# A change to a kernel

A Trainium2 kernel in raw Bass. Each change is traced through the code before it is run; then its result is given, and at the end why.

## The inputs

From the reference program:

~~~python
kernel_name = 'mk_adj_preln_d1_adj_r2_369c6d'
~~~

The reference program's inputs, by name, type and shape:

~~~text
x: float32 [64, 128, 128]
adj: float32 [64, 128, 128]
L0_gnn_w_se: float32 [3, 128]
L0_gnn_b_se: float32 [3]
L0_gnn_conv1_w: float32 [128, 128, 1]
L0_gnn_bn1_g: float32 [128]
L0_gnn_bn1_b: float32 [128]
L0_gnn_bn1_m: float32 [128]
L0_gnn_bn1_v: float32 [128]
L0_gnn_conv2_w: float32 [128, 128, 17]
L0_gnn_bn2_g: float32 [128]
L0_gnn_bn2_b: float32 [128]
L0_gnn_bn2_m: float32 [128]
L0_gnn_bn2_v: float32 [128]
L0_gnn_w_msg: float32 [128, 128]
L0_gnn_b_msg: float32 [128]
L0_gnn_w_ih: float32 [384, 256]
L0_gnn_b_ih: float32 [384]
L0_gnn_w_hh: float32 [384, 128]
L0_gnn_b_hh: float32 [384]
~~~

## The kernel

This version passes the check below. Parts that the changes do not touch are left out, as marked.

~~~python
from contextlib import ExitStack
import concourse.bass as bass
from concourse import mybir
F32 = mybir.dt.float32
F32R = mybir.dt.float32r
ALU = mybir.AluOpType
ACT = mybir.ActivationFunctionType
P = 128
NB = 64
GB = 8
CB = 4
NCH = GB // CB
NG = NB // GB
CW = CB * P
GW = GB * P
TAPS = 17
EPS = 1e-5
CPAD, UPAD, VPAD = P + 8, P // 2 + 4, P // 4 + 4
HALF, QUART = P // 2, P // 4
ORDER = "bac"
LEN1 = {"a": (TAPS + 1) // 2, "b": (TAPS + 1) // 2, "c": TAPS // 2}
def sub_taps():
    at, out = 0, []
    for u in ORDER:
        for v in ORDER:
            n = LEN1[u] // 2 if v == "c" else (LEN1[u] + 1) // 2
            out.append((at, n))
            at += n
    return out, at
SUBS, NT = sub_taps()
CONV1, MSG = NT, NT + 1
def IH(gate, part):
    return NT + 2 + 2 * gate + part
def HH(gate):
    return NT + 8 + gate
SE = NT + 11
NBLK = NT + 12
R, Z, N = 0, 1, 2
Z_BANK = (6, 2)
S_ROWS = (0, 32, 64)
SK = 67
(G1, G2, B1, B2, M1, M2, V1, V2, BIR, BIZ, BIN, BHR, BHZ, BHN,
 SC1, SC2, C1B, C2B, HR, HZ, HN, T1) = range(22)
def gnn_kernel(nc, x, adj, w_se, b_se, conv1_w, bn1_g, bn1_b, bn1_m, bn1_v, conv2_w, bn2_g, bn2_b,
               bn2_m, bn2_v, w_msg, b_msg, w_ih, b_ih, w_hh, b_hh, out):
    ctx = ExitStack()
    with ctx:
        def sb(name, shape, dt=F32):
            return ctx.enter_context(nc.sbuf_tensor(name, shape, dt))
        def sem(name):
            return ctx.enter_context(nc.semaphore(name))
        ident = sb("ident", [P, P])
        par = sb("par", [P, 24])
        se_b = sb("se_b", [SK, 1])
# ... lines 55 to 82 left out
        left = sb("left", [SK, GB, P])
        right = sb("right", [SK, GB, P])
# ... lines 85 to 91 left out
        def cut(width, which):
            a = spans[which]
            spans[which] += width
            assert spans[which] <= 9216
            return scratch[:, a:a + width]
# ... lines 97 to 99 left out
        w1_raw, msg_raw, se_raw = cut(P, 0), cut(P, 0), cut(P, 0)
# ... lines 101 to 108 left out
        gr = [cut(CW, 1) for _ in range(NCH)]
        gz = [cut(CW, 1) for _ in range(NCH)]
        gw = [cut(CW, 1) for _ in range(NCH)]
        bank = [ctx.enter_context(nc.psum_tensor(f"bank{i}", [P, CW], F32)) for i in range(8)]
        w1_landed, w_landed, se_landed, c2_landed = (
            sem("w1_landed"), sem("w_landed"), sem("se_landed"), sem("c2_landed"))
        bn_landed, gb_landed, bm_landed = sem("bn_landed"), sem("gb_landed"), sem("bm_landed")
        x_landed = [sem(f"x_landed{c}") for c in range(NCH)]
        xres_landed = [sem(f"xres_landed{c}") for c in range(NCH)]
        mask_landed = sem("mask_landed")
        out_stored = [sem(f"out_stored{c}") for c in range(NCH)]
        pool_set, pool_par, ident_ready = sem("pool_set"), sem("pool_par"), sem("ident_ready")
        pads_set, bias_set, w1_scaled, f1_ac, f1_b, fs_b, fs_ac = (
            sem("pads_set"), sem("bias_set"), sem("w1_scaled"), sem("f1_ac"), sem("f1_b"), sem("fs_b"),
            sem("fs_ac"))
        wt_ps, wt_hi_ready, wt_lo_ready = sem("wt_ps"), sem("wt_hi_ready"), sem("wt_lo_ready")
# ... lines 125 to 128 left out
        conv1_ps, c_ready, u_ready, t_ready, v_hi_ready, v_lob_ready, v_loac_ready = (
            sem("conv1_ps"), sem("c_ready"), sem("u_ready"), sem("t_ready"), sem("v_hi_ready"),
            sem("v_lob_ready"), sem("v_loac_ready"))
        conv2_ps, mbs_ready, m_ready, p_ready, y_ready, xc_hi_ready, xc_lo_ready = (
            sem("conv2_ps"), sem("mbs_ready"), sem("m_ready"), sem("p_ready"), sem("y_ready"),
            sem("xc_hi_ready"), sem("xc_lo_ready"))
        s_ps, s_ready, sq_ready, dist_ps, e_ready, a_ready = (
            sem("s_ps"), sem("s_ready"), sem("sq_ready"), sem("dist_ps"),
            sem("e_ready"), sem("a_ready"))
        at_ps, at_ready, msg_ps, msg_sum_ready, msg_ready = (
            sem("at_ps"), sem("at_ready"), sem("msg_ps"), sem("msg_sum_ready"), sem("msg_ready"))
        nmp_ps, n_hi_ready, n_lo_ready = sem("nmp_ps"), sem("n_hi_ready"), sem("n_lo_ready")
        ghn_ps, r_ps, gin_ps, z_ps, ghn_ready, r_ready, z_ready = (
            sem("ghn_ps"), sem("r_ps"), sem("gin_ps"), sem("z_ps"), sem("ghn_ready"), sem("r_ready"),
# ... lines 143 to 149 left out
        def tap1(u, k):
            return f1["a" if u == "b" and k >= LEN1["c"] else u][:, k, :]
        def tap2(u, v, k):
            if v == "b" and 2 * k + 1 < LEN1[u]:
                return fs[u][:, k, :]
            return tap1(u, 2 * k + (v == "c"))
# ... lines 156 to 160 left out
        lots = [list(range(i, min(i + CB, NBLK))) for i in range(NT, NBLK, CB)]
        plain = len(lots)
        assert plain == 3 and lots[0][0] == CONV1
        lots[0], lots[1] = lots[1], lots[0]
        lots += [list(range(i, min(i + CB, NT))) for i in range(0, NT, CB)]
        assert len(lots) == plain + 10
        LOT_BANK = (2, 3, 4) + (7, 3, 0, 1) * 3
        def vec(a):
            return a.rearrange("(p a) -> p a", a=1)
        def v_src(q):
            u, v = ORDER[q // 3], ORDER[q % 3]
            if v != "b":
                return vt[:, 2 * (q // 3) + (v == "c"), :, :]
            return u_view(u, -1, 1 + QUART, 1)
        def u_view(u, first, count, phase):
            if u == "b":
                a = 2 * (2 * first + phase) + 1 + 4
                return cp[:, :, a:a + 4 * (count - 1) + 1:4]
            a = 2 * first + phase + 2
            return (ua if u == "a" else uc)[:, :, a:a + 2 * (count - 1) + 1:2]
        block = ctx.enter_context(nc.Block())
        @block.sync
        def _(sp):
            def load_x(g, c):
                sp.dma_start(xin[:, c], x_v[NCH * g + c]).then_inc(x_landed[c], 16)
            def load_mask(g):
                sp.dma_start(mask, adj_v[g]).then_inc(mask_landed, 16)
            for c in range(NCH):
                load_x(0, c)
            sp.dma_start(w1_raw, conv1_w.rearrange("o c k -> o (c k)")).then_inc(w1_landed, 16)
            sp.dma_start(ih_raw, w_ih.rearrange("(g p) (k c) -> p g k c", g=3, k=2)).then_inc(w_landed, 16)
            sp.dma_start(w2, conv2_w).then_inc(c2_landed, 16)
            sp.dma_start(hh_raw, w_hh.rearrange("(g p) c -> p g c", g=3)).then_inc(w_landed, 16)
            sp.dma_start(msg_raw, w_msg).then_inc(w_landed, 16)
            sp.wait_ge(pool_set, 2)
            for r in S_ROWS:
                sp.dma_start(se_raw[r:r + 3, :], w_se).then_inc(se_landed, 16)
            for r in S_ROWS:
                sp.dma_start(se_b[r:r + 3, :], vec(b_se)).then_inc(se_landed, 16)
            sp.dma_start(bm[:], b_msg.partition_broadcast(P)).then_inc(bm_landed, 16)
            sp.wait_ge(hn_ready, NCH)
            for c in range(NCH):
                load_x(1, c)
            sp.wait_ge(f1_ac, 2)
            load_mask(0)
            def body(g, ahead, ahead2):
                for c in range(NCH):
                    previous(sp, out_ready, NCH * g)
                    sp.dma_start(xres[:, c], x_v[NCH * g + c]).then_inc(xres_landed[c], 16)
                if ahead:
                    sp.wait_ge(a_ready, NCH * g + NCH)
                    load_mask(g + 1)
                if ahead2:
                    sp.wait_ge(hn_ready, NCH * g + 2 * NCH)
                    for c in range(NCH):
                        load_x(g + 2, c)
                for c in range(NCH):
                    sp.wait_ge(out_ready, NCH * g + c + 1)
                    sp.dma_start(out_v[NCH * g + c], outb[:, c]).then_inc(out_stored[c], 16)
            body(0, True, True)
            with sp.Fori(1, NG - 2) as g:
                body(g, True, True)
            body(NG - 2, True, False)
            body(NG - 1, False, False)
            for c in range(NCH):
                sp.wait_ge(out_stored[c], 16 * NG)
        @block.gpsimd
        def _(pool):
            pool.memset(se_raw, 0.0).then_inc(pool_set, 1)
            pool.memset(se_b[:], 0.0).then_inc(pool_set, 1)
            pool.memset(ident[:], 0.0).then_inc(pool_set, 1)
            pool.memset(neg_half[:], -0.5).then_inc(pool_set, 1)
            pool.memset(right[:], 0.0).then_inc(pool_set, 1)
            pool.wait_ge(pool_set, 5)
            pool.affine_select(out=ident[:], in_=ident[:], compare_op=ALU.not_equal, fill=1.0, base=0,
                               pattern=[[-1, P]], channel_multiplier=1).then_inc(ident_ready, 1)
            pool.wait_ge(ident_ready, 1)
            pool.memset(right[64:67], -0.5).then_inc(pool_set, 1)
            def ln_scale(n):
                pool.wait_ge(vpe_ready, n)
                pool.tensor_tensor(rstd[:], vpe[:], neg_half[:], ALU.pow).then_inc(rstd_ready, 1)
            def cols(i):
                return par[:, i:i + 2]
            pool.wait_ge(pool_set, 6)
            pool.wait_ge(bn_landed, 8 * 16)
            pool.tensor_scalar(cols(V1), cols(V1), EPS, None, ALU.add).then_inc(pool_par, 1)
            pool.wait_ge(pool_par, 1)
            pool.tensor_tensor(cols(SC1), cols(V1), neg_half[:, 0:2], ALU.pow).then_inc(pool_par, 1)
            pool.wait_ge(pool_par, 2)
            pool.tensor_tensor(cols(SC1), cols(SC1), cols(G1), ALU.mult).then_inc(pool_par, 1)
            ln_scale(1)
            pool.wait_ge(pool_par, 3)
            pool.tensor_tensor(cols(C1B), cols(M1), cols(SC1), ALU.mult).then_inc(pool_par, 1)
            pool.wait_ge(pool_par, 4)
            pool.tensor_tensor(cols(C1B), cols(B1), cols(C1B), ALU.subtract).then_inc(pool_par, 1)
            pool.wait_ge(f1_ac, 2)
            for u in "ac":
                h = LEN1[u] // 2
                pool.tensor_tensor(fs[u], f1[u][:, 0:2 * h:2, :], f1[u][:, 1:2 * h:2, :],
                                   ALU.add).then_inc(fs_ac, 1)
            def level1(g):
                pool.wait_ge(c_ready, NCH * g + NCH)
                previous(pool, t_ready, 6 * g)
                previous(pool, v_hi_ready, 9 * g)
                n = UPAD - 1
                pool.tensor_tensor(ua[:, :, 0:n], cp[:, :, 0:2 * n:2], cp[:, :, 1:2 * n:2],
                                   ALU.subtract).then_inc(u_ready, 1)
                pool.tensor_tensor(uc[:, :, 0:n], cp[:, :, 2:2 * n + 2:2], cp[:, :, 1:2 * n:2],
                                   ALU.subtract).then_inc(u_ready, 1)
            def v_low(g, q):
                pool.wait_ge(v_hi_ready, 9 * g + q + 1)
                pool.tensor_tensor(v_lo[:, q, :, 1:QUART + 2], v_src(q), v_hi[:, q, :, 1:QUART + 2],
                                   ALU.subtract).then_inc(v_loac_ready, 1)
            def body(g, ahead):
                level1(g)
                for q in range(3, 6):
                    v_low(g, q)
                for c in range(NCH):
                    cs = slice(c * CB, (c + 1) * CB)
                    pool.wait_ge(e_ready, NCH * g + c + 1)
                    if c == 0:
                        pool.wait_ge(mask_landed, 16 * g + 16)
                    pool.tensor_tensor(aff[:, cs, :], aff[:, cs, :], mask[:, cs, :],
                                       ALU.mult).then_inc(a_ready, 1)
                for q in range(6, 9):
                    v_low(g, q)
                if ahead:
                    ln_scale(g + 2)
                pool.wait_ge(m_ready, 6 * g + 2)
                hv = hf[:].rearrange("p (b j t) -> p b j t", j=HALF, t=2)
                previous(pool, y_ready, 2 * g)
                pool.tensor_tensor(pa, hv[:, :, :, 0], mb[:], ALU.add).then_inc(p_ready, 1)
                pool.tensor_tensor(pc, hv[:, :, :, 1], mb[:], ALU.add).then_inc(p_ready, 1)
                for c in range(NCH):
                    pool.wait_ge(cand_ready, NCH * g + c + 1)
                    previous(pool, ot_ps, NCH * g)
                    pool.tensor_tensor(gw[c], hf2[:, c * CW:(c + 1) * CW], gn[c],
                                       ALU.subtract).then_inc(diff_ready, 1)
            body(0, True)
            with pool.Fori(1, NG - 1) as g:
                body(g, True)
            body(NG - 1, False)
        @block.scalar
        def _(act):
            for i, p in ((V1, bn1_v), (V2, bn2_v), (G1, bn1_g), (G2, bn2_g), (M1, bn1_m), (M2, bn2_m),
                         (B1, bn1_b), (B2, bn2_b)):
                act.dma_start(par[:, i:i + 1], vec(p)).then_inc(bn_landed, 16)
            for i in range(3):
                act.dma_start(par[:, BIR + i:BIR + i + 1], vec(b_ih[i * P:(i + 1) * P])).then_inc(gb_landed, 16)
                act.dma_start(par[:, BHR + i:BHR + i + 1], vec(b_hh[i * P:(i + 1) * P])).then_inc(gb_landed, 16)
            def h_rows(g, c, first=False):
                cs = slice(c * CW, (c + 1) * CW)
                act.wait_ge(ht_ps, NCH * g + c + 1)
                if not first:
                    previous(act, hf2_ready, g)
                    previous(act, p_ready, 2 * g)
                    act.wait_ge(msg_ps, NCH * g)
                    act.wait_ge(h_used, NCH * (g - 1) + c + 1)
                act.activation(hf[:, cs], bank[c][:], ACT.Relu).then_inc(hf_ready, 1)
                act.activation(h_hi[:, cs], bank[c][:], ACT.Relu).then_inc(h_hi_ready, 1)
            def lot_high(n):
                lot = lots[n]
                act.wait_ge(wt_ps, n + 1)
                w, src = len(lot), bank[LOT_BANK[n]]
                if MSG in lot:
                    a = (MSG - lot[0]) * P
                    act.activation(wt_msg[:], src[:, a:a + P], ACT.Copy)
                act.activation(wt_hi[:, lot[0]:lot[0] + w, :], src[:, 0:w * P], ACT.Copy).then_inc(wt_hi_ready, 1)
            def v_high(g, q):
                u, v = ORDER[q // 3], ORDER[q % 3]
                if v != "b":
                    act.wait_ge(t_ready, 6 * g + 2 * (q // 3) + (v == "c") + 1)
                elif u != "b":
                    act.wait_ge(u_ready, 2 * g + "ac".index(u) + 1)
                else:
                    act.wait_ge(c_ready, NCH * g + NCH)
                previous(act, conv2_ps, 9 * g)
                act.activation(v_hi[:, q, :, 1:QUART + 2], v_src(q), ACT.Copy).then_inc(v_hi_ready, 1)
            def m_shared(g, u):
                act.wait_ge(conv2_ps, 9 * g + 3 * u + 1)
                previous(act, m_ready, 6 * g + 2 * u)
                src = bank[0][:, 0:GB * QUART].rearrange("p (b l) -> p b l", l=QUART)
                if u == 0:
                    act.activation(mbs[:], src, ACT.Identity, bias=par[:, C2B:C2B + 1]).then_inc(mbs_ready, 1)
                else:
                    act.activation(mbs[:], src, ACT.Copy).then_inc(mbs_ready, 1)
            def at_rows(g, c):
                act.wait_ge(at_ps, NCH * g + c + 1)
                act.activation(aff_t[:, c * CB:(c + 1) * CB, :], bank[3][:], ACT.Copy).then_inc(at_ready, 1)
            def n_high(g, c):
                act.wait_ge(nmp_ps, NCH * g + c + 1)
                act.activation(n_hi[:, c * CW:(c + 1) * CW], bank[6 + c][:], ACT.Copy).then_inc(n_hi_ready, 1)
            def squares(g, c):
                act.wait_ge(s_ps, NCH * g + c + 1)
                for dst, r in ((right, 32), (left, 64)):
                    act.activation(dst[r:r + 3, c * CB:(c + 1) * CB, :], bank[4 + c][r:r + 3, :], ACT.Square,
                                   bias=se_b[r:r + 3, 0:1]).then_inc(sq_ready, 1)
            def head(g):
                for c in range(NCH):
                    act.wait_ge(conv1_ps, NCH * g + c + 1)
                    previous(act, u_ready, 2 * g)
                    previous(act, v_lob_ready, 3 * g)
                    act.activation(cp[:, c * CB:(c + 1) * CB, 4:4 + P],
                                   bank[c][:].rearrange("p (b n) -> p b n", n=P), ACT.Relu,
                                   bias=par[:, C1B:C1B + 1]).then_inc(c_ready, 1)
                v_high(g, 0)
                squares(g, 0)
                v_high(g, 1)
                v_high(g, 2)
                squares(g, 1)
            def body(g, ahead):
                v_high(g, 3)
                for c in range(NCH):
                    act.wait_ge(msg_sum_ready, NCH * g + c + 1)
                    m = msg[:, c * CB:(c + 1) * CB, :]
                    act.activation(m, m, ACT.Relu).then_inc(msg_ready, 1)
                m_shared(g, 0)
                v_high(g, 4)
                v_high(g, 5)
                previous(act, diff_ready, NCH * g)
                act.activation(hf2[:], hf[:], ACT.Copy).then_inc(hf2_ready, 1)
                for c in range(NCH):
                    act.wait_ge(dist_ps, NCH * g + c + 1)
                    act.activation(aff[:, c * CB:(c + 1) * CB, :], bank[4 + c][:], ACT.Exp,
                                   scale=2.0).then_inc(e_ready, 1)
                for q in range(6, 9):
                    v_high(g, q)
                m_shared(g, 1)
                at_rows(g, 0)
                at_rows(g, 1)
                m_shared(g, 2)
                n_high(g, 0)
                n_high(g, 1)
                for c in range(NCH):
                    act.wait_ge(y_ready, 2 * g + 2)
                    cs = slice(c * CW, (c + 1) * CW)
                    act.activation(xc_hi[:, cs], y[:, cs], ACT.Relu).then_inc(xc_hi_ready, 1)
                for c in range(NCH):
                    previous(act, o_ready, NCH * g)
                    act.wait_ge(ghn_ps, NCH * g + c + 1)
                    act.activation(gn[c], bank[3][:], ACT.Identity, bias=par[:, HN:HN + 1],
                                   scale=0.5).then_inc(ghn_ready, 1)
                    if ahead:
                        h_rows(g + 1, c)
                    act.wait_ge(r_ps, NCH * g + c + 1)
                    act.activation(gr[c], bank[4][:], ACT.Tanh, bias=par[:, HR:HR + 1],
                                   scale=0.5).then_inc(r_ready, 1)
                    act.wait_ge(v_ready, NCH * g + c + 1)
                    act.activation(gn[c], gn[c], ACT.Tanh, bias=par[:, BIN:BIN + 1]).then_inc(cand_ready, 1)
                    act.wait_ge(z_ps, NCH * g + c + 1)
                    act.activation(gz[c], bank[Z_BANK[c]][:], ACT.Tanh, bias=par[:, HZ:HZ + 1],
                                   scale=0.5).then_inc(z_ready, 1)
                if ahead:
                    head(g + 1)
            act.wait_ge(pool_par, 3)
            act.wait_ge(c2_landed, 16)
            w2k = w2.rearrange("p c k -> p k c")
            for i, u in enumerate("ac"):
                act.activation(f1[u], w2k[:, i:TAPS:2, :], ACT.Copy, scale=par[:, SC2:SC2 + 1]).then_inc(f1_ac, 1)
            for n in range(plain):
                lot_high(n)
            for c in range(NCH):
                h_rows(0, c, first=True)
            act.wait_ge(pads_set, 8)
            act.wait_ge(bias_set, 3)
            act.wait_ge(pool_set, 6)
            act.wait_ge(pool_par, 5)
            act.wait_ge(se_landed, 6 * 16)
            head(0)
            for n in range(plain, len(lots)):
                lot_high(n)
            body(0, True)
            with act.Fori(1, NG - 1) as g:
                body(g, True)
            body(NG - 1, False)
        @block.vector
        def _(dve):
            def ln_stats(g):
                for c in range(NCH):
                    dve.wait_ge(x_landed[c], 16 * g + 16)
                    for b in range(CB):
                        last = dve.bn_stats(stats[:, c * CB + b, :], xin[:, c, b, :])
                last.then_inc(stats_ready, 1)
            def ln_moments(g):
                for b in range(GB):
                    last = dve.bn_aggr(mv[:, b, :], stats[:, b, :])
                last.then_inc(mv_ready, 1)
                dve.wait_ge(mv_ready, g + 1)
                previous(dve, rstd_ready, g)
                dve.tensor_scalar(vpe[:], mv[:, :, 1], EPS, None, ALU.add).then_inc(vpe_ready, 1)
            def ln_rows(g):
                dve.wait_ge(rstd_ready, g + 1)
                previous(dve, ht_ps, NCH * g)
                for b in range(GB):
                    c, i = b // CB, b % CB
                    last = dve.tensor_scalar(hn[:, c, i, :], xin[:, c, i, :], mv[:, b, 0:1], rstd[:, b:b + 1],
                                             ALU.subtract, ALU.mult)
                    if i == CB - 1:
                        last.then_inc(hn_ready, 1)
            def h_low(g, c):
                cs = slice(c * CW, (c + 1) * CW)
                dve.wait_ge(h_hi_ready, NCH * g + c + 1)
                dve.tensor_tensor(h_lo[:, cs], hf[:, cs], h_hi[:, cs], ALU.subtract).then_inc(h_lo_ready, 1)
            dve.memset(cp[:, :, 0:4], 0.0).then_inc(pads_set, 1)
            dve.memset(cp[:, :, 4 + P:CPAD], 0.0).then_inc(pads_set, 1)
            for v in (v_hi, v_lo):
                dve.memset(v[:, :, :, 0:1].bitcast(F32), 0.0).then_inc(pads_set, 1)
                dve.memset(v[:, :, :, QUART + 2:VPAD].bitcast(F32), 0.0).then_inc(pads_set, 1)
            dve.memset(left[:], 0.0).then_inc(pads_set, 1)
            dve.wait_ge(pads_set, 7)
            dve.memset(left[32:35], -0.5).then_inc(pads_set, 1)
            ln_stats(0)
            dve.wait_ge(stats_ready, 1)
            ln_moments(0)
            dve.wait_ge(pool_par, 3)
            dve.wait_ge(w1_landed, 16)
            dve.tensor_scalar(w1_raw, w1_raw, par[:, SC1:SC1 + 1], None, ALU.mult).then_inc(w1_scaled, 1)
            ln_rows(0)
            dve.wait_ge(gb_landed, 6 * 16)
            dve.tensor_tensor(par[:, HR:HR + 2], par[:, BIR:BIR + 2], par[:, BHR:BHR + 2],
                              ALU.add).then_inc(bias_set, 1)
            dve.tensor_scalar(par[:, HN:HN + 1], par[:, BHN:BHN + 1], 0.5, None, ALU.mult).then_inc(bias_set, 1)
            dve.wait_ge(bias_set, 2)
            dve.tensor_scalar(par[:, HR:HR + 2], par[:, HR:HR + 2], 0.5, None, ALU.mult).then_inc(bias_set, 1)
            def lot_low(n):
                lot = lots[n]
                dve.wait_ge(wt_hi_ready, n + 1)
                w = len(lot)
                bs = slice(lot[0], lot[0] + w)
                dve.tensor_tensor(wt_lo[:, bs, :], bank[LOT_BANK[n]][:, 0:w * P].rearrange("p (b c) -> p b c", c=P),
                                  wt_hi[:, bs, :], ALU.subtract).then_inc(wt_lo_ready, 1)
            def level2(g, u):
                name = ORDER[u]
                if name == "b":
                    dve.wait_ge(c_ready, NCH * g + NCH)
                else:
                    dve.wait_ge(u_ready, 2 * g + "ac".index(name) + 1)
                previous(dve, v_hi_ready, 9 * g)
                previous(dve, v_loac_ready, 6 * g)
                n = QUART + 1
                odd = u_view(name, -1, n, 1)
                dve.tensor_tensor(vt[:, 2 * u], u_view(name, -1, n, 0), odd, ALU.subtract).then_inc(t_ready, 1)
                dve.tensor_tensor(vt[:, 2 * u + 1], u_view(name, 0, n, 0), odd, ALU.subtract).then_inc(t_ready, 1)
            def join(g, u):
                dst = (mb, ma, mc)[u]
                dst = dst[:].rearrange("p b (l t) -> p b l t", t=2)
                dve.wait_ge(mbs_ready, 3 * g + u + 1)
                for t in range(2):
                    dve.wait_ge(conv2_ps, 9 * g + 3 * u + 2 + t)
                    if u == 0 and t == 0:
                        previous(dve, p_ready, 2 * g)
                    src = bank[1 + t][:, 0:GB * QUART].rearrange("p (b l) -> p b l", l=QUART)
                    dve.tensor_tensor(dst[:, :, :, t], src, mbs[:], ALU.add).then_inc(m_ready, 1)
            def join_y(g, t):
                dve.wait_ge(m_ready, 6 * g + 4 + 2 * t)
                dve.wait_ge(p_ready, 2 * g + t + 1)
                yv = y.rearrange("p (b j t) -> p b j t", j=HALF, t=2)
                dve.tensor_tensor(yv[:, :, :, t], (ma, mc)[t][:], (pa, pc)[t], ALU.add).then_inc(y_ready, 1)
            def side_rows(g, c):
                dve.wait_ge(s_ps, NCH * g + c + 1)
                for side in (left, right):
                    dve.tensor_scalar(side[0:3, c * CB:(c + 1) * CB, :],
                                      bank[4 + c][0:3, :].rearrange("p (b n) -> p b n", n=P),
                                      se_b[0:3, 0:1], None, ALU.add).then_inc(s_ready, 1)
            def v_low(g, q):
                dve.wait_ge(v_hi_ready, 9 * g + q + 1)
                dve.tensor_tensor(v_lo[:, q, :, 1:QUART + 2], v_src(q), v_hi[:, q, :, 1:QUART + 2],
                                  ALU.subtract).then_inc(v_lob_ready, 1)
            def head(g):
                level2(g, 0)
                v_low(g, 0)
                side_rows(g, 0)
                v_low(g, 1)
                v_low(g, 2)
                side_rows(g, 1)
            def body(g, ahead):
                def n_low(c):
                    cs = slice(c * CW, (c + 1) * CW)
                    dve.wait_ge(n_hi_ready, NCH * g + c + 1)
                    dve.tensor_tensor(n_lo[:, cs], bank[6 + c][:], n_hi[:, cs], ALU.subtract).then_inc(n_lo_ready, 1)
                level2(g, 1)
                for c in range(NCH):
                    dve.wait_ge(msg_ps, NCH * g + c + 1)
                    dve.tensor_tensor(msg[:, c * CB:(c + 1) * CB, :],
                                      bank[Z_BANK[c]][:].rearrange("p (b d) -> p b d", d=P),
                                      bm[:].unsqueeze(1).broadcast_to([P, CB, P]), ALU.add).then_inc(msg_sum_ready, 1)
                level2(g, 2)
                if ahead:
                    ln_stats(g + 1)
                    dve.wait_ge(stats_ready, g + 2)
                join(g, 0)
                if ahead:
                    ln_moments(g + 1)
                join(g, 1)
                if ahead:
                    ln_rows(g + 1)
                join_y(g, 0)
                n_low(0)
# ... lines 559 to 566 left out
                def reset(c):
                    dve.wait_ge(r_ready, NCH * g + c + 1)
                    dve.scalar_tensor_tensor(out=gn[c], in0=gr[c], scalar=1.0, in1=gn[c], op0=ALU.add,
                                             op1=ALU.mult).then_inc(rg_ready, 1)
                    dve.wait_ge(rg_ready, NCH * g + c + 1)
                    dve.wait_ge(gin_ps, NCH * g + c + 1)
                    dve.tensor_tensor(gn[c], bank[5][:], gn[c], ALU.add).then_inc(v_ready, 1)
                def update(c):
                    dve.wait_ge(z_ready, NCH * g + c + 1)
                    dve.wait_ge(diff_ready, NCH * g + c + 1)
                    dve.scalar_tensor_tensor(out=gw[c], in0=gz[c], scalar=1.0, in1=gw[c], op0=ALU.add,
                                             op1=ALU.mult).then_inc(zd_ready, 1)
                    dve.wait_ge(zd_ready, NCH * g + c + 1)
                    dve.scalar_tensor_tensor(out=gw[c], in0=gw[c], scalar=0.5, in1=gn[c], op0=ALU.mult,
                                             op1=ALU.add).then_inc(o_ready, 1)
                def residual(c):
                    dve.wait_ge(ot_ps, NCH * g + c + 1)
                    dve.wait_ge(xres_landed[c], 16 * g + 16)
                    previous(dve, out_stored[c], 16 * g)
                    dve.tensor_tensor(outb[:, c], bank[7][:].rearrange("p (b n) -> p b n", n=P), xres[:, c],
                                      ALU.add).then_inc(out_ready, 1)
                if ahead:
                    h_low(g + 1, 0)
# ... lines 590 to 604 left out
            n = LEN1["c"]
            dve.tensor_tensor(f1["b"][:, 0:n, :], f1["a"][:, 0:n, :], f1["c"], ALU.add).then_inc(f1_b, 1)
            dve.wait_ge(f1_b, 1)
            dve.tensor_tensor(fs["b"], f1["b"][:, 0:n:2, :], f1["b"][:, 1:n:2, :], ALU.add).then_inc(fs_b, 1)
            dve.wait_ge(se_landed, 6 * 16)
            dve.wait_ge(bm_landed, 16)
            dve.wait_ge(pads_set, 8)
            head(0)
            for n in range(plain, len(lots)):
                lot_low(n)
            body(0, True)
            with dve.Fori(1, NG - 1) as g:
                body(g, True)
            body(NG - 1, False)
        @block.tensor
        def _(pe):
            def three(dst, blk, hi, lo, start, stop):
                pe.matmul(dst, wt_hi[:, blk, :], hi, start=start, stop=False)
                pe.matmul(dst, wt_hi[:, blk, :], lo, start=False, stop=False)
                return pe.matmul(dst, wt_lo[:, blk, :], hi, start=False, stop=stop)
            def h_transpose(g, c):
                pe.wait_ge(hn_ready, NCH * g + c + 1)
                previous(pe, mbs_ready, 3 * g) if c == 0 else previous(pe, m_ready, 6 * g)
                for b in range(CB):
                    last = pe.transpose(bank[c][:, b * P:(b + 1) * P], hn[:, c, b, :], ident[:])
                last.then_inc(ht_ps, 1)
            def lot_transpose(n):
                if n > plain:
                    before = [m for m in range(n) if LOT_BANK[m] == LOT_BANK[n]]
                    if before:
                        pe.wait_ge(wt_lo_ready, before[-1] + 1)
                    else:
                        pe.wait_ge(c_ready, NCH)
                for i, blk in enumerate(lots[n]):
                    last = pe.transpose(bank[LOT_BANK[n]][:, i * P:(i + 1) * P], blocks[blk], ident[:])
                last.then_inc(wt_ps, 1)
            def sub_conv(g, q):
                at, n = SUBS[q]
                u, v = q // 3, q % 3
                if u == 0:
                    pe.wait_ge(v_lob_ready, 3 * g + q + 1)
                    if v == 2:
                        pe.wait_ge(msg_sum_ready, NCH * g + NCH)
                else:
                    pe.wait_ge(v_loac_ready, 6 * g + q - 2)
                    if v == 0:
                        previous(pe, mbs_ready, 3 * g + u)
                    else:
                        pe.wait_ge(m_ready, 6 * g + 2 * (u - 1) + v)
                dst = bank[v][:, 0:GB * QUART].rearrange("p (b l) -> p b l", l=QUART)
                for i in range(n):
                    last = three(dst, at + i, v_hi[:, q, :, i:i + QUART], v_lo[:, q, :, i:i + QUART],
                                 i == 0, i == n - 1)
                last.then_inc(conv2_ps, 1)
            def gates(g, c, ahead):
                cs = slice(c * CW, (c + 1) * CW)
                h = (h_hi[:, cs], h_lo[:, cs])
                nm = (n_hi[:, cs], n_lo[:, cs])
                xc = (xc_hi[:, cs], xc_lo[:, cs])
                pe.wait_ge(at_ready, NCH * g + NCH) if c == 0 else previous(pe, ghn_ready, NCH * g + c)
                three(bank[3][:], HH(N), *h, True, True).then_inc(ghn_ps, 1)
                pe.wait_ge(e_ready, NCH * g + NCH) if c == 0 else previous(pe, r_ready, NCH * g + c)
                three(bank[4][:], HH(R), *h, True, False)
                pe.wait_ge(m_ready, 6 * g + 6) if c else pe.wait_ge(n_lo_ready, NCH * g + 1)
                zb = bank[Z_BANK[c]][:]
                three(zb, HH(Z), *h, True, False).then_inc(h_used, 1)
                if ahead:
                    h_transpose(g + 1, c)
# ... lines 673 to 678 left out
                pe.wait_ge(xc_lo_ready, NCH * g + c + 1)
                three(bank[4][:], IH(R, 0), *xc, False, True).then_inc(r_ps, 1)
                three(bank[5][:], IH(N, 0), *xc, False, True).then_inc(gin_ps, 1)
                three(zb, IH(Z, 0), *xc, False, True).then_inc(z_ps, 1)
            def out_transpose(g, c):
                pe.wait_ge(o_ready, NCH * g + c + 1)
                if c:
                    previous(pe, out_ready, NCH * g + c)
                for b in range(CB):
                    last = pe.transpose(bank[7][:, b * P:(b + 1) * P], gw[c][:, b * P:(b + 1) * P], ident[:])
                last.then_inc(ot_ps, 1)
            def a_transpose(g, c):
                pe.wait_ge(a_ready, NCH * g + c + 1)
                previous(pe, ghn_ready, NCH * g) if c == 0 else pe.wait_ge(at_ready, NCH * g + c)
                for b in range(CB):
                    last = pe.transpose(bank[3][:, b * P:(b + 1) * P], aff[:, c * CB + b, :], ident[:])
                last.then_inc(at_ps, 1)
# ... lines 696 to 704 left out
            def head(g):
                for c in range(NCH):
                    cs = slice(c * CW, (c + 1) * CW)
                    pe.wait_ge(h_lo_ready, NCH * g + c + 1)
                    three(bank[c][:], CONV1, h_hi[:, cs], h_lo[:, cs], True, True).then_inc(conv1_ps, 1)
                for c in range(NCH):
                    cs = slice(c * CW, (c + 1) * CW)
                    previous(pe, r_ready, NCH * g) if c == 0 else previous(pe, v_ready, NCH * g)
                    dst = bank[4 + c][0:96, :]
                    pe.matmul(dst, wt_hi[:, SE, 0:96], h_hi[:, cs], start=True, stop=False)
                    pe.matmul(dst, wt_hi[:, SE, 0:96], h_lo[:, cs], start=False, stop=False)
                    pe.matmul(dst, wt_lo[:, SE, 0:96], h_hi[:, cs], start=False, stop=True).then_inc(s_ps, 1)
                for c in range(NCH):
                    previous(pe, z_ready, NCH * (g - 1) + c + 1)
                    for b in range(CB):
                        hs = slice((c * CB + b) * P, (c * CB + b + 1) * P)
                        last = pe.matmul(bank[Z_BANK[c]][:, b * P:(b + 1) * P], hf[:, hs], wt_msg[:],
                                         start=True, stop=True)
                    last.then_inc(msg_ps, 1)
            def distance(g, c):
                pe.wait_ge(s_ready, 2 * (NCH * g + c + 1))
                pe.wait_ge(sq_ready, 2 * (NCH * g + c + 1))
                for b in range(CB):
                    last = pe.matmul(bank[4 + c][:, b * P:(b + 1) * P], left[:, c * CB + b, :],
                                     right[:, c * CB + b, :], start=True, stop=True)
                last.then_inc(dist_ps, 1)
            def body(g, ahead):
                for q in range(9):
                    sub_conv(g, q)
                    if q == 1:
                        distance(g, 0)
                        distance(g, 1)
                    if q in (4, 5):
                        a_transpose(g, q - 4)
                    if q in (6, 7):
                        gather(g, q - 6)
                gates(g, 0, ahead)
                gates(g, 1, ahead)
                out_transpose(g, 0)
                if ahead:
                    head(g + 1)
                out_transpose(g, 1)
# ... lines 747 to 750 left out
            lot_transpose(1)
            pe.wait_ge(se_landed, 6 * 16)
            lot_transpose(2)
            for c in range(NCH):
                h_transpose(0, c)
            pe.wait_ge(wt_lo_ready, plain)
            head(0)
            for n in range(plain, len(lots)):
                if n == plain:
                    pe.wait_ge(fs_b, 1)
                if n == plain + 3:
                    pe.wait_ge(fs_ac, 2)
                lot_transpose(n)
            pe.wait_ge(wt_lo_ready, len(lots))
            pe.wait_ge(pads_set, 8)
            pe.wait_ge(pool_set, 6)
            body(0, True)
            with pe.Fori(1, NG - 1) as g:
                body(g, True)
            body(NG - 1, False)
def previous(engine, semaphore, count):
    if not isinstance(count, int) or count > 0:
        engine.wait_ge(semaphore, count)
_INS = ["x", "adj", "w_se", "b_se", "conv1_w", "bn1_g", "bn1_b", "bn1_m", "bn1_v", "conv2_w", "bn2_g", "bn2_b",
        "bn2_m", "bn2_v", "w_msg", "b_msg", "w_ih", "b_ih", "w_hh", "b_hh"]
def kernel(**inputs):
# ... lines 777 to 781 left out
    for name in _INS:
        a = np.ascontiguousarray(inputs[name if name in ("x", "adj") else "L0_gnn_" + name])
        arrays[f"in_{name}"] = a
        args.append(nc.dram_tensor(f"in_{name}", a.shape, mybir.dt.from_np(a.dtype), kind="ExternalInput").ap())
    out = nc.dram_tensor("out", (NB, P, P), F32, kind="ExternalOutput").ap()
# ... lines 787 to 789 left out
~~~

## The check

Each version is built for the chip and then run in the instruction-level simulator with its race detector on. The run must end, and the outputs must be finite and agree with the reference within bounds. A version can fail by a data race, a semaphore race, a deadlock, NaN or inf, wrong values, a read of memory that it has not written, or a refusal by the build. The simulator fills memory that was never written with NaN and refuses most reads of bytes that still belong to an earlier tile.

## Change 1, to the kernel above

~~~diff
--- before.py
+++ after.py
@@ -112,7 +112,7 @@
         bank = [ctx.enter_context(nc.psum_tensor(f"bank{i}", [P, CW], F32)) for i in range(8)]
         w1_landed, w_landed, se_landed, c2_landed = (
             sem("w1_landed"), sem("w_landed"), sem("se_landed"), sem("c2_landed"))
-        bn_landed, gb_landed, bm_landed = sem("bn_landed"), sem("gb_landed"), sem("bm_landed")
+        bn_landed, bn_off_landed, gb_landed, bm_landed = sem("bn_landed"), sem("bn_off_landed"), sem("gb_landed"), sem("bm_landed")
         x_landed = [sem(f"x_landed{c}") for c in range(NCH)]
         xres_landed = [sem(f"xres_landed{c}") for c in range(NCH)]
         mask_landed = sem("mask_landed")
@@ -132,8 +132,8 @@
         conv2_ps, mbs_ready, m_ready, p_ready, y_ready, xc_hi_ready, xc_lo_ready = (
             sem("conv2_ps"), sem("mbs_ready"), sem("m_ready"), sem("p_ready"), sem("y_ready"),
             sem("xc_hi_ready"), sem("xc_lo_ready"))
-        s_ps, s_ready, sq_ready, dist_ps, e_ready, a_ready = (
-            sem("s_ps"), sem("s_ready"), sem("sq_ready"), sem("dist_ps"),
+        s_ps, s_ready, side_ready, dist_ps, e_ready, a_ready = (
+            sem("s_ps"), sem("s_ready"), sem("side_ready"), sem("dist_ps"),
             sem("e_ready"), sem("a_ready"))
         at_ps, at_ready, msg_ps, msg_sum_ready, msg_ready = (
             sem("at_ps"), sem("at_ready"), sem("msg_ps"), sem("msg_sum_ready"), sem("msg_ready"))
@@ -164,7 +164,10 @@
         lots[0], lots[1] = lots[1], lots[0]
         lots += [list(range(i, min(i + CB, NT))) for i in range(0, NT, CB)]
         assert len(lots) == plain + 10
-        LOT_BANK = (2, 3, 4) + (7, 3, 0, 1) * 3
+        LOT_BANK = (2, 3, 4, 7, 3, 0, 1, 7) + (3, 7, 3, 7, 3)
+        EARLY = plain + 5
+        def lot_of(blk):
+            return plain + blk // CB
         def vec(a):
             return a.rearrange("(p a) -> p a", a=1)
         def v_src(q):
@@ -192,11 +195,9 @@
             sp.dma_start(w2, conv2_w).then_inc(c2_landed, 16)
             sp.dma_start(hh_raw, w_hh.rearrange("(g p) c -> p g c", g=3)).then_inc(w_landed, 16)
             sp.dma_start(msg_raw, w_msg).then_inc(w_landed, 16)
-            sp.wait_ge(pool_set, 2)
-            for r in S_ROWS:
-                sp.dma_start(se_raw[r:r + 3, :], w_se).then_inc(se_landed, 16)
-            for r in S_ROWS:
-                sp.dma_start(se_b[r:r + 3, :], vec(b_se)).then_inc(se_landed, 16)
+            for i in range(3):
+                sp.dma_start(par[:, BIR + i:BIR + i + 1], vec(b_ih[i * P:(i + 1) * P])).then_inc(gb_landed, 16)
+                sp.dma_start(par[:, BHR + i:BHR + i + 1], vec(b_hh[i * P:(i + 1) * P])).then_inc(gb_landed, 16)
             sp.dma_start(bm[:], b_msg.partition_broadcast(P)).then_inc(bm_landed, 16)
             sp.wait_ge(hn_ready, NCH)
             for c in range(NCH):
@@ -234,6 +235,9 @@
             pool.wait_ge(pool_set, 5)
             pool.affine_select(out=ident[:], in_=ident[:], compare_op=ALU.not_equal, fill=1.0, base=0,
                                pattern=[[-1, P]], channel_multiplier=1).then_inc(ident_ready, 1)
+            for r in S_ROWS:
+                pool.dma_start(se_raw[r:r + 3, :], w_se).then_inc(se_landed, 16)
+                pool.dma_start(se_b[r:r + 3, :], vec(b_se)).then_inc(se_landed, 16)
             pool.wait_ge(ident_ready, 1)
             pool.memset(right[64:67], -0.5).then_inc(pool_set, 1)
             def ln_scale(n):
@@ -242,14 +246,15 @@
             def cols(i):
                 return par[:, i:i + 2]
             pool.wait_ge(pool_set, 6)
-            pool.wait_ge(bn_landed, 8 * 16)
+            ln_scale(1)
+            pool.wait_ge(bn_landed, 4 * 16)
             pool.tensor_scalar(cols(V1), cols(V1), EPS, None, ALU.add).then_inc(pool_par, 1)
             pool.wait_ge(pool_par, 1)
             pool.tensor_tensor(cols(SC1), cols(V1), neg_half[:, 0:2], ALU.pow).then_inc(pool_par, 1)
             pool.wait_ge(pool_par, 2)
             pool.tensor_tensor(cols(SC1), cols(SC1), cols(G1), ALU.mult).then_inc(pool_par, 1)
-            ln_scale(1)
             pool.wait_ge(pool_par, 3)
+            pool.wait_ge(bn_off_landed, 4 * 16)
             pool.tensor_tensor(cols(C1B), cols(M1), cols(SC1), ALU.mult).then_inc(pool_par, 1)
             pool.wait_ge(pool_par, 4)
             pool.tensor_tensor(cols(C1B), cols(B1), cols(C1B), ALU.subtract).then_inc(pool_par, 1)
@@ -271,7 +276,7 @@
                 pool.wait_ge(v_hi_ready, 9 * g + q + 1)
                 pool.tensor_tensor(v_lo[:, q, :, 1:QUART + 2], v_src(q), v_hi[:, q, :, 1:QUART + 2],
                                    ALU.subtract).then_inc(v_loac_ready, 1)
-            def body(g, ahead):
+            def body(g, ahead, first=False):
                 level1(g)
                 for q in range(3, 6):
                     v_low(g, q)
@@ -286,6 +291,8 @@
                     v_low(g, q)
                 if ahead:
                     ln_scale(g + 2)
+                if first:
+                    pool.wait_ge(wt_ps, len(lots))
                 pool.wait_ge(m_ready, 6 * g + 2)
                 hv = hf[:].rearrange("p (b j t) -> p b j t", j=HALF, t=2)
                 previous(pool, y_ready, 2 * g)
@@ -296,18 +303,16 @@
                     previous(pool, ot_ps, NCH * g)
                     pool.tensor_tensor(gw[c], hf2[:, c * CW:(c + 1) * CW], gn[c],
                                        ALU.subtract).then_inc(diff_ready, 1)
-            body(0, True)
+            body(0, True, first=True)
             with pool.Fori(1, NG - 1) as g:
                 body(g, True)
             body(NG - 1, False)
         @block.scalar
         def _(act):
-            for i, p in ((V1, bn1_v), (V2, bn2_v), (G1, bn1_g), (G2, bn2_g), (M1, bn1_m), (M2, bn2_m),
-                         (B1, bn1_b), (B2, bn2_b)):
+            for i, p in ((V1, bn1_v), (V2, bn2_v), (G1, bn1_g), (G2, bn2_g)):
                 act.dma_start(par[:, i:i + 1], vec(p)).then_inc(bn_landed, 16)
-            for i in range(3):
-                act.dma_start(par[:, BIR + i:BIR + i + 1], vec(b_ih[i * P:(i + 1) * P])).then_inc(gb_landed, 16)
-                act.dma_start(par[:, BHR + i:BHR + i + 1], vec(b_hh[i * P:(i + 1) * P])).then_inc(gb_landed, 16)
+            for i, p in ((M1, bn1_m), (M2, bn2_m), (B1, bn1_b), (B2, bn2_b)):
+                act.dma_start(par[:, i:i + 1], vec(p)).then_inc(bn_off_landed, 16)
             def h_rows(g, c, first=False):
                 cs = slice(c * CW, (c + 1) * CW)
                 act.wait_ge(ht_ps, NCH * g + c + 1)
@@ -350,11 +355,11 @@
             def n_high(g, c):
                 act.wait_ge(nmp_ps, NCH * g + c + 1)
                 act.activation(n_hi[:, c * CW:(c + 1) * CW], bank[6 + c][:], ACT.Copy).then_inc(n_hi_ready, 1)
-            def squares(g, c):
+            def side_rows(g, c):
                 act.wait_ge(s_ps, NCH * g + c + 1)
-                for dst, r in ((right, 32), (left, 64)):
-                    act.activation(dst[r:r + 3, c * CB:(c + 1) * CB, :], bank[4 + c][r:r + 3, :], ACT.Square,
-                                   bias=se_b[r:r + 3, 0:1]).then_inc(sq_ready, 1)
+                for dst, r, func in ((right, 32, ACT.Square), (left, 64, ACT.Square), (right, 0, ACT.Identity)):
+                    act.activation(dst[r:r + 3, c * CB:(c + 1) * CB, :], bank[4 + c][r:r + 3, :], func,
+                                   bias=se_b[r:r + 3, 0:1]).then_inc(side_ready, 1)
             def head(g):
                 for c in range(NCH):
                     act.wait_ge(conv1_ps, NCH * g + c + 1)
@@ -364,12 +369,15 @@
                                    bank[c][:].rearrange("p (b n) -> p b n", n=P), ACT.Relu,
                                    bias=par[:, C1B:C1B + 1]).then_inc(c_ready, 1)
                 v_high(g, 0)
-                squares(g, 0)
+                side_rows(g, 0)
                 v_high(g, 1)
                 v_high(g, 2)
-                squares(g, 1)
-            def body(g, ahead):
+                side_rows(g, 1)
+            def body(g, ahead, first=False):
                 v_high(g, 3)
+                if first:
+                    for n in range(EARLY, EARLY + 2):
+                        lot_high(n)
                 for c in range(NCH):
                     act.wait_ge(msg_sum_ready, NCH * g + c + 1)
                     m = msg[:, c * CB:(c + 1) * CB, :]
@@ -385,6 +393,9 @@
                                    scale=2.0).then_inc(e_ready, 1)
                 for q in range(6, 9):
                     v_high(g, q)
+                if first:
+                    for n in range(EARLY + 2, len(lots)):
+                        lot_high(n)
                 m_shared(g, 1)
                 at_rows(g, 0)
                 at_rows(g, 1)
@@ -412,13 +423,13 @@
                                    scale=0.5).then_inc(z_ready, 1)
                 if ahead:
                     head(g + 1)
+            for n in range(plain):
+                lot_high(n)
             act.wait_ge(pool_par, 3)
             act.wait_ge(c2_landed, 16)
             w2k = w2.rearrange("p c k -> p k c")
             for i, u in enumerate("ac"):
                 act.activation(f1[u], w2k[:, i:TAPS:2, :], ACT.Copy, scale=par[:, SC2:SC2 + 1]).then_inc(f1_ac, 1)
-            for n in range(plain):
-                lot_high(n)
             for c in range(NCH):
                 h_rows(0, c, first=True)
             act.wait_ge(pads_set, 8)
@@ -427,9 +438,9 @@
             act.wait_ge(pool_par, 5)
             act.wait_ge(se_landed, 6 * 16)
             head(0)
-            for n in range(plain, len(lots)):
+            for n in range(plain, EARLY):
                 lot_high(n)
-            body(0, True)
+            body(0, True, first=True)
             with act.Fori(1, NG - 1) as g:
                 body(g, True)
             body(NG - 1, False)
@@ -472,10 +483,10 @@
             ln_stats(0)
             dve.wait_ge(stats_ready, 1)
             ln_moments(0)
+            ln_rows(0)
             dve.wait_ge(pool_par, 3)
             dve.wait_ge(w1_landed, 16)
             dve.tensor_scalar(w1_raw, w1_raw, par[:, SC1:SC1 + 1], None, ALU.mult).then_inc(w1_scaled, 1)
-            ln_rows(0)
             dve.wait_ge(gb_landed, 6 * 16)
             dve.tensor_tensor(par[:, HR:HR + 2], par[:, BIR:BIR + 2], par[:, BHR:BHR + 2],
                               ALU.add).then_inc(bias_set, 1)
@@ -518,10 +529,9 @@
                 dve.tensor_tensor(yv[:, :, :, t], (ma, mc)[t][:], (pa, pc)[t], ALU.add).then_inc(y_ready, 1)
             def side_rows(g, c):
                 dve.wait_ge(s_ps, NCH * g + c + 1)
-                for side in (left, right):
-                    dve.tensor_scalar(side[0:3, c * CB:(c + 1) * CB, :],
-                                      bank[4 + c][0:3, :].rearrange("p (b n) -> p b n", n=P),
-                                      se_b[0:3, 0:1], None, ALU.add).then_inc(s_ready, 1)
+                dve.tensor_scalar(left[0:3, c * CB:(c + 1) * CB, :],
+                                  bank[4 + c][0:3, :].rearrange("p (b n) -> p b n", n=P),
+                                  se_b[0:3, 0:1], None, ALU.add).then_inc(s_ready, 1)
             def v_low(g, q):
                 dve.wait_ge(v_hi_ready, 9 * g + q + 1)
                 dve.tensor_tensor(v_lo[:, q, :, 1:QUART + 2], v_src(q), v_hi[:, q, :, 1:QUART + 2],
@@ -533,22 +543,30 @@
                 v_low(g, 1)
                 v_low(g, 2)
                 side_rows(g, 1)
-            def body(g, ahead):
+            def body(g, ahead, first=False):
                 def n_low(c):
                     cs = slice(c * CW, (c + 1) * CW)
                     dve.wait_ge(n_hi_ready, NCH * g + c + 1)
                     dve.tensor_tensor(n_lo[:, cs], bank[6 + c][:], n_hi[:, cs], ALU.subtract).then_inc(n_lo_ready, 1)
-                level2(g, 1)
+                if first:
+                    level2(g, 1)
+                    for n in range(EARLY, EARLY + 2):
+                        lot_low(n)
                 for c in range(NCH):
                     dve.wait_ge(msg_ps, NCH * g + c + 1)
                     dve.tensor_tensor(msg[:, c * CB:(c + 1) * CB, :],
                                       bank[Z_BANK[c]][:].rearrange("p (b d) -> p b d", d=P),
                                       bm[:].unsqueeze(1).broadcast_to([P, CB, P]), ALU.add).then_inc(msg_sum_ready, 1)
+                if not first:
+                    level2(g, 1)
                 level2(g, 2)
                 if ahead:
                     ln_stats(g + 1)
                     dve.wait_ge(stats_ready, g + 2)
                 join(g, 0)
+                if first:
+                    for n in range(EARLY + 2, len(lots)):
+                        lot_low(n)
                 if ahead:
                     ln_moments(g + 1)
                 join(g, 1)
@@ -610,9 +628,9 @@
             dve.wait_ge(bm_landed, 16)
             dve.wait_ge(pads_set, 8)
             head(0)
-            for n in range(plain, len(lots)):
+            for n in range(plain, EARLY):
                 lot_low(n)
-            body(0, True)
+            body(0, True, first=True)
             with dve.Fori(1, NG - 1) as g:
                 body(g, True)
             body(NG - 1, False)
@@ -638,8 +656,10 @@
                 for i, blk in enumerate(lots[n]):
                     last = pe.transpose(bank[LOT_BANK[n]][:, i * P:(i + 1) * P], blocks[blk], ident[:])
                 last.then_inc(wt_ps, 1)
-            def sub_conv(g, q):
+            def sub_conv(g, q, first):
                 at, n = SUBS[q]
+                if first:
+                    pe.wait_ge(wt_lo_ready, lot_of(at + n - 1) + 1)
                 u, v = q // 3, q % 3
                 if u == 0:
                     pe.wait_ge(v_lob_ready, 3 * g + q + 1)
@@ -722,15 +742,20 @@
                                          start=True, stop=True)
                     last.then_inc(msg_ps, 1)
             def distance(g, c):
-                pe.wait_ge(s_ready, 2 * (NCH * g + c + 1))
-                pe.wait_ge(sq_ready, 2 * (NCH * g + c + 1))
+                pe.wait_ge(s_ready, NCH * g + c + 1)
+                pe.wait_ge(side_ready, 3 * (NCH * g + c + 1))
                 for b in range(CB):
                     last = pe.matmul(bank[4 + c][:, b * P:(b + 1) * P], left[:, c * CB + b, :],
                                      right[:, c * CB + b, :], start=True, stop=True)
                 last.then_inc(dist_ps, 1)
-            def body(g, ahead):
+            def body(g, ahead, first=False):
                 for q in range(9):
-                    sub_conv(g, q)
+                    sub_conv(g, q, first)
+                    if first:
+                        for n in {1: (0, 1), 2: (2,), 3: (3, 4)}.get(q, ()):
+                            lot_transpose(EARLY + n)
+                    if first and q == 4:
+                        pe.wait_ge(wt_lo_ready, len(lots))
                     if q == 1:
                         distance(g, 0)
                         distance(g, 1)
@@ -755,16 +780,16 @@
                 h_transpose(0, c)
             pe.wait_ge(wt_lo_ready, plain)
             head(0)
-            for n in range(plain, len(lots)):
+            for n in range(plain, EARLY):
                 if n == plain:
                     pe.wait_ge(fs_b, 1)
                 if n == plain + 3:
                     pe.wait_ge(fs_ac, 2)
                 lot_transpose(n)
-            pe.wait_ge(wt_lo_ready, len(lots))
+            pe.wait_ge(wt_lo_ready, EARLY)
             pe.wait_ge(pads_set, 8)
             pe.wait_ge(pool_set, 6)
-            body(0, True)
+            body(0, True, first=True)
             with pe.Fori(1, NG - 1) as g:
                 body(g, True)
             body(NG - 1, False)
~~~

### Trace

1. The diff, hunk by hunk.
 - New semaphore `bn_off_landed`; `sq_ready` becomes `side_ready`.
 - `LOT_BANK` becomes 2,3,4,7,3,0,1,7,3,7,3,7,3; `EARLY` = 8; `lot_of` is added.
 - SP takes the gate-bias loads (`gb_landed`); Pool takes the `se_raw`/`se_b` loads (`se_landed`).
 - Pool: `ln_scale(1)` moves ahead of the batch-norm work, whose wait splits into `bn_landed` 64 and `bn_off_landed` 64. Body 0 gains `wait_ge(wt_ps, len(lots))`.
 - ACT: parameter loads are split; `squares` becomes `side_rows` with a third read of rows 0:3 into `right`; the plain lots precede `f1`; lots 8 to 12 move into body 0.
 - DVE: `ln_rows(0)` is earlier; `side_rows` writes only `left`; lots 8 to 12 move into body 0; `level2(g, 1)` moves after the message sums for later g.
 - PE: lots 8 to 12 are transposed inside body 0; `sub_conv` gains a `wt_lo_ready` wait; `distance` has new counts.

2. Parameter loads. V1, V2, G1 and G2 give `bn_landed` 64, the sum of its four DMAs. `cols(V1)` covers V1 and V2; `cols(G1)` covers G1 and G2. M1, M2, B1 and B2 give `bn_off_landed` 64 before `cols(C1B)` is computed. `gb_landed` still totals 6*16, now all from SP. Each wait needs the full sum, as the Trainium skill's DMA page requires of completion counts. Closed.

3. Are the `se` rows zeroed before Pool's loads? `pool.wait_ge(pool_set, 5)` precedes them, so both memsets have completed. There are six DMAs, `se_landed` 96; PE waits for it before `lot_transpose(2)`, and ACT and DVE wait before their heads. Closed by that wait.

4. Startup cycle? Pool's `ln_scale(1)` needs `vpe_ready` 1, which DVE gives in `ln_moments(0)` after only x loads. DVE `ln_rows(0)` needs `rstd_ready` 1, given before any batch-norm wait. DVE then needs `pool_par` 3, which needs only DMAs. ACT now runs `lot_high(0..2)` first; the CONV1 lot rests on the scaled `w1_raw` and the SE lot on `se_landed`, neither of which needs `f1_ac`. The PE lines before `lot_transpose(1)` are partly left out. No cycle in the printed lines.

5. Lots and banks. NT is 5+5+4+5+5+4+4+4+4 = 40, ten lots, numbers 3 to 12.
 - Lots 5 and 6 on banks 0 and 1 wait for `c_ready` 2.
 - Lot 7 (bank 7) waits for `wt_lo_ready` 4, lot 8 (bank 3) 5, lot 9 (bank 7) 8, lot 10 (bank 3) 9, lot 11 (bank 7) 10, lot 12 (bank 3) 11.
 - `lot_low` comes after `lot_high` through `wt_hi_ready`, so the low increment means both readers are done.
 - Bank 3 next holds `a_transpose`, and bank 7 is read by `n_high` after a gather; `wait_ge(wt_lo_ready, len(lots))` at q == 4 precedes both calls. Closed.

6. Are weights ready? Last blocks by q are 4, 9, 13, 18, 23, 27, 31, 35, 39, so the waits are 5, 6, 7, 8, 9, 10, 11, 12, 13. Each equals the lot number plus one. Closed.

7. Deadlock in body 0?
 - PE: q0, q1, T8, T9, both distances, q2, T10, q3, T11, T12, q4.
 - DVE: `level2(0, 1)`, low 8 and 9, message sums, `level2(0, 2)`, statistics, `join(0, 0)`, low 10 to 12.
 - ACT: v_high 3, high 8 and 9, message Relu, `m_shared(0, 0)`, v_high 4 and 5, Exp, v_high 6 to 8, high 10 to 12.
 - q2 needs `msg_sum_ready` 2, reached after T9. T12 needs low 10, which follows `join(0, 0)` needing `conv2_ps` 3 from q2. q4 needs `m_ready` 1 from that join. v_high 4 needs `t_ready` 3, given before the sums; v_high 6 to 8 need `u_ready` 2 and `t_ready` 5 and 6, given by `level1(0)` and `level2(0, 2)`.
 - Pool's `ln_scale(2)` follows `ln_moments(1)`, after low 12. Everything advances.

8. Scratch overlay: does a body buffer overwrite `f1` or `fs` while lots 8 to 12 still read them? Pool waits for `wt_ps` 13 before `pa` and `pc`; `y` follows `p_ready`, and ACT's `gn` follows `y_ready`. `aff`, `msg` and `vt` are written earlier in body 0; their declarations are in omitted lines, so nothing can be claimed of them.

9. Later trips. At g = 3, `level2(3, 1)` follows two sums needing `msg_ps` 8, which come from PE's head(3) and rest on nothing from that level2. v_high 4 comes after the Relus, which wait for the same sums. No cycle. `previous` on `v_hi_ready` 27 and `v_loac_ready` 18 still guards `vt`.

10. `distance` counts. `s_ready` gets one increment per half: 1, 2, ..., 16, each the waited `NCH * g + c + 1`. `side_ready` gets three per half: 3, 6, ..., 48. Zeroing of `right` is covered by ACT's `pool_set` 6 and of `left` by `pads_set` 8. Overwriting `right[0:3]` for g+1 follows `s_ps`, which PE raises after the in-order distances of g. Operand order is closed.

11. The new PSUM read. ACT does `bank[4 + c][r:r + 3, :]` with r = 32, 64 and now 0. DVE does `bank[4 + c][0:3, :]`. Both wait only for `s_ps` at `NCH * g + c + 1`. Before, ACT touched quadrants 1 and 2 and DVE quadrant 0 of that bank; now both read quadrant 0, at the same bytes. The Trainium skill's PSUM page states that two engines on one bank and quadrant at once collide, a ScalarE read with a VectorE read included, and that different quadrants run clean.

12. Does anything order those two reads? For c = 0, DVE's `v_low(g, 0)` waits for `v_hi_ready` 9g+1, which ACT raises before `side_rows(g, 0)`; that places DVE's read after v_high 0 only. ACT's Identity read waits for nothing of DVE's. For c = 1, DVE waits for `v_hi_ready` 9g+3, again raised before ACT's `side_rows(g, 1)`. `s_ready` and `side_ready` are consumed only by PE among the printed lines. ACT's two Squares come first, which delays its row-0 read, but a delay is not an order. The pair is open in every trip, from g = 0.

13. Weighing. Lots, counts, loads and cycles close. The remaining fault is the unordered pair of reads of bank 4 (and 5), quadrant 0, by ACT and DVE. Values would be right if the reads miss each other in time, and a detector that ignores read pairs would let it through, so doubt remains. The forecast is a PSUM bank conflict, met first at bank 4 in `side_rows(0, 0)`.

Verdict before the run: it fails with a data race (chance of passing: 42 in 100).

### Result

The version failed with a data race.

~~~text
PsumBankConflict: PSUM bank conflict (core 0): DVE READ(bank4) and the earlier Activation READ(bank4) both use PSUM bank 4, partitions 0-31, and nothing orders them: the earlier instruction is Activation instruction #24 and engine DVE is only synchronized with Activation instructions through #21.
Prior Instruction I-368 : ACT Activation out=[dt.float32@right_set:[[1024, 3], [1, 512]]] in=[dt.float32@bank4_set:[[512, 3], [1, 512]], dt.float32@se_b_set:[[1, 3], [1, 1]], 1, 0] func=ActivationFunctionType.Identity  update:S[side_ready]++1
Current Instruction I-789 : DVE TensorScalarPtr wait:S[s_ps]>=1 out=[dt.float32@left_set:[[1024, 3], [1, 512]]] in=[dt.float32@bank4_set:[[512, 3], [1, 512]], dt.float32@se_b_set:[[1, 3], [1, 1]]] op0=AluOpType.add reverse0=False op1=AluOpType.bypass reverse1=False apply_transpose=False is_tensor_scalar_addr=False is_scalar_tensor_tensor=False is_tensor_tensor_scan=False negate_second_output=False  update:S[s_ready]++1
~~~

## Trying a fix

Step 12 found it: Activation #24 is the Identity read of bank4, after v_high 0 (#21) and two Squares; I-789 is DVE's read into `left`, synchronized only through #21. DVE must wait for each half's third `side_ready`, which covers bank 5 too.

~~~diff
--- before.py
+++ after.py
@@ -530,4 +530,5 @@
             def side_rows(g, c):
                 dve.wait_ge(s_ps, NCH * g + c + 1)
+                dve.wait_ge(side_ready, 3 * (NCH * g + c + 1))
                 dve.tensor_scalar(left[0:3, c * CB:(c + 1) * CB, :],
                                   bank[4 + c][0:3, :].rearrange("p (b n) -> p b n", n=P),
~~~

Each half's third ACT increment comes from the Identity read, so DVE reads after it in every trip. No cycle arises: before `side_rows(g, 1)`, ACT needs `t_ready` only from DVE's `level2(g, 0)`, which precedes both waits. The counts match those `distance` uses. The remaining risk is a hidden fault, mainly scratch buffers overlaying `f1` or `fs` while lots 8 to 12 read them, since those declarations are left out. Chance of passing: 80 in 100.

The patched version passed the check.

The run confirms that the added wait closes the reported pair and brings no deadlock under the check; the patched version was not run on a chip. It cures the fault. DVE's row-0 copy gives up overlap with the Identity, and also with the two Squares, which use other quadrants. The one line covers both banks. The forecast's scratch worry, which it tied to left-out declarations, did not show.

## Why change 1 failed

The deciding rule, stated by the Trainium skill's PSUM page and enforced by the check, is that two engines may not use one bank and 32-partition quadrant at once, reads included. In the first kernel the protection was by quadrant: DVE made both copies of rows 0 to 2 itself, and ACT's Squares read only rows 32 to 34 and 64 to 66. The skill page reports error 1004 and mostly wrong data for colliding ScalarE and VectorE reads, so a run on a chip would be harmed whenever the two reads overlap.

The trace in hindsight. Steps 11 and 12 decided it, and both hold; the message confirms the c = 0 pair. Step 13's doubt about a checker that ignores read pairs is settled: the check rejects them.

Steps 4 and 8 leaned on left-out lines. The patched version keeps the lines they examined and passed, so the check found no startup cycle and no scratch overlay fault.

To carry over. When a change adds or moves one engine's PSUM access, a read included, compare its bank and 32-partition quadrant with those of every other engine's accesses, even at other rows or columns. Where both match, look for a chain of waits that orders the two, directly or through other engines; a common wait on the producer does not order two readers.
